# Reordered attention step schedule with a later V projection, and the expert slot loops unrolled by eight with early expert-index loads

A Trainium2 kernel in raw Bass, reviewed for correctness before it was run.

## The reference

~~~python
import numpy as np
import jax
import jax.numpy as jnp
def _softmax(x, axis=-1):
    return jax.nn.softmax(x, axis=axis)
def _gelu(x):
    return jax.nn.gelu(x, approximate=True)
def _silu(x):
    return jax.nn.silu(x)
def _sigmoid(x):
    return jax.nn.sigmoid(x)
def _layernorm(x, axis=-1, eps=1e-05):
    m = jnp.mean(x, axis=axis, keepdims=True)
    v = jnp.var(x, axis=axis, keepdims=True)
    return (x - m) / jnp.sqrt(v + eps)
def _scatter_add(tgt, idx, src, axis=0):
    return tgt.at[idx].add(src)
def _segment_sum(src, seg, n):
    return jax.ops.segment_sum(src, seg, n)
kernel_name = 'mk_prb_d1_jaxref_r8_cf0fcd'
def setup_inputs(seed: int=0):
    np.random.seed(seed)
    _w = jnp.asarray
    def _L0_attn_setup():
        import jax, jax.numpy as jnp
        import numpy as np
        N_HEAD = 16
        NEG_INF = jnp.finfo(jnp.float32).min
        key = jax.random.key(seed)
        k1, k2, k3, k4 = jax.random.split(key, 4)
        B, T, C = (4, 256, 128)
        x = jax.random.normal(k1, (B, T, C), dtype=jnp.float32)
        w_attn = jax.random.normal(k2, (C, 3 * C), dtype=jnp.float32) * C ** (-0.5)
        w_proj = jax.random.normal(k3, (C, C), dtype=jnp.float32) * C ** (-0.5)
        decay_raw = jax.random.normal(k4, (N_HEAD,), dtype=jnp.float32)
        return {'x': x, 'w_attn': w_attn, 'w_proj': w_proj, 'decay_raw': decay_raw}
    _L0_attn_in = _L0_attn_setup()
    def _L0_ffn_setup():
        import jax, jax.numpy as jnp
        import numpy as np
        B, T, D = (2, 256, 128)
        E, DFF, TOPK = (8, 512, 2)
        TEMPERATURE = 1.0
        key = jax.random.key(seed)
        k_x, k_w1, k_w2, k_r = jax.random.split(key, 4)
        x = jax.random.normal(k_x, (B, T, D), dtype=jnp.float32)
        W1 = jax.random.normal(k_w1, (E, DFF, D), dtype=jnp.float32) * 0.02
        W2 = jax.random.normal(k_w2, (E, D, DFF), dtype=jnp.float32) * 0.02
        Wr = jax.random.normal(k_r, (E, D), dtype=jnp.float32) * 0.02
        return {'x': x, 'W1': W1, 'W2': W2, 'Wr': Wr}
    _L0_ffn_in = _L0_ffn_setup()
    _d = {'L0_attn_x': _L0_attn_in['x'], 'L0_attn_w_attn': _L0_attn_in['w_attn'], 'L0_attn_w_proj': _L0_attn_in['w_proj'], 'L0_attn_decay_raw': _L0_attn_in['decay_raw'], 'L0_ffn_W1': _L0_ffn_in['W1'], 'L0_ffn_W2': _L0_ffn_in['W2'], 'L0_ffn_Wr': _L0_ffn_in['Wr']}
    _x0 = _d['L0_attn_x']
    _d['L0_attn_x'] = jax.random.normal(jax.random.fold_in(jax.random.key(seed), 1), (8, 512, 128), dtype=_x0.dtype)
    del _x0
    return _d
def reference(L0_attn_x, L0_attn_w_attn, L0_attn_w_proj, L0_attn_decay_raw, L0_ffn_W1, L0_ffn_W2, L0_ffn_Wr):
    def _L0_attn_ref(x, w_attn, w_proj, decay_raw):
        import jax, jax.numpy as jnp
        import numpy as np
        N_HEAD = 16
        NEG_INF = jnp.finfo(jnp.float32).min
        B, T, C = x.shape
        H = N_HEAD
        D = C // H
        qkv = x @ w_attn
        q, k, v = jnp.split(qkv, 3, axis=-1)
        q = q.reshape(B, T, H, D).transpose(0, 2, 1, 3)
        k = k.reshape(B, T, H, D).transpose(0, 2, 1, 3)
        v = v.reshape(B, T, H, D).transpose(0, 2, 1, 3)
        idx = jnp.arange(T)
        causal = jnp.where(idx[None, :] > idx[:, None], NEG_INF, 0.0).astype(jnp.float32)
        decay = jax.nn.softplus(decay_raw)
        dist = jnp.maximum(idx[:, None] - idx[None, :], 0).astype(jnp.float32)
        log1p_dist = jnp.log1p(dist)
        logw = -jnp.log1p(decay[:, None, None] * log1p_dist)
        attn_mask = causal[None, :, :] + logw
        scores = jnp.einsum('bhqd,bhkd->bhqk', q, k) * (1.0 / jnp.sqrt(jnp.float32(D)))
        scores = scores + attn_mask[None]
        att = jax.nn.softmax(scores, axis=-1)
        y = jnp.einsum('bhqk,bhkd->bhqd', att, v)
        y = y.transpose(0, 2, 1, 3).reshape(B, T, C)
        return y @ w_proj
    def _L0_ffn_ref(x, W1, W2, Wr):
        import jax, jax.numpy as jnp
        import numpy as np
        B, T, D = (2, 256, 128)
        E, DFF, TOPK = (8, 512, 2)
        TEMPERATURE = 1.0
        logits = jnp.einsum('btd,ed->bte', x, Wr)
        probs = jax.nn.softmax(logits / TEMPERATURE, axis=-1)
        topk_vals, topk_idx = jax.lax.top_k(probs, TOPK)
        router_weights = topk_vals / topk_vals.sum(-1, keepdims=True)
        one_hot = jax.nn.one_hot(topk_idx, E, dtype=x.dtype)
        gate = jnp.einsum('btk,btke->bte', router_weights, one_hot)
        h = jax.nn.silu(jnp.einsum('btd,efd->btef', x, W1))
        y = jnp.einsum('btef,edf->bted', h, W2)
        out = jnp.einsum('bte,bted->btd', gate, y)
        return out
    x = L0_attn_x
    xn = _layernorm(x, axis=-1)
    x = x + _L0_attn_ref(xn, L0_attn_w_attn, L0_attn_w_proj, L0_attn_decay_raw) + _L0_ffn_ref(xn, L0_ffn_W1, L0_ffn_W2, L0_ffn_Wr)
    return x
_drawn_inputs = setup_inputs
def setup_inputs(seed=0):
    import zlib
    import numpy as np
    out = dict(_drawn_inputs(seed))
    spreads = {}
    factors = {}
    for name, (base, spread) in spreads.items():
        noise = np.random.default_rng([zlib.crc32(name.encode()), seed]).standard_normal(out[name].shape)
        drawn = base * np.exp(spread * noise) if base else spread * noise
        out[name] = jnp.asarray(drawn.astype(out[name].dtype))
    for name, factor in factors.items():
        out[name] = (out[name] * factor).astype(out[name].dtype)
    return out
~~~

## The kernel before

This version passed the check below.

Parts that the change does not touch are left out, as marked.

~~~python
from contextlib import ExitStack
import concourse.bass as bass
from concourse import mybir
F32 = mybir.dt.float32
F32R = mybir.dt.float32r
I32 = mybir.dt.int32
U32 = mybir.dt.uint32
BF16 = mybir.dt.bfloat16
ALU = mybir.AluOpType
ACT = mybir.ActivationFunctionType
AX = mybir.AxisListType
P = 128
BATCH, SEQ, C = 8, 512, 128
HEADS = 16
HD = C // HEADS
QUADS = 4
QROWS = P // QUADS
GROUPS = HEADS // QUADS
NGROUP = BATCH * GROUPS
TILES = SEQ // P
NTILE = BATCH * TILES
EXPERTS, DFF = 8, 512
FT = DFF // P
EPS = 1e-5
SCALE = float(HD) ** -0.5
NEG = -3.0e38
ROW_HI, ROW_LO, ROW_HI2 = 8, 16, 24
P1_UNITS = 10
P2_UNITS = 5
DVE_UNITS = (4,)
POOL_UNITS = (0, 1, 2, 3)
P1_ALL, P2_ALL = P1_UNITS * NGROUP, P2_UNITS * NGROUP
TOPK = 2
SLOTS_USED = (BATCH * SEQ * TOPK + EXPERTS * (P - 1)) // P
SLOTS = -(-SLOTS_USED // 4) * 4
ROW = C + 2
NOWHERE = 1 << 20
PICKS_STEP, GAP_STEP = 12, 13
TWO23 = 8388608.0
LOOP_FIRST, LOOP_SLOTS, LOOP_TIMES = 5, 8, 3
LAST_SLOT = NGROUP + 5
def slot_steps(n):
    steps = []
    def step(kind, index, limit, *more):
        if 0 <= index < limit:
            steps.append((kind, index - n, *more))
    def per_batch(kind, phase):
        if (n - phase) % GROUPS == 0:
            b = (n - phase) // GROUPS
            if 0 <= b < BATCH and b >= {"XT": 2, "QA": 1, "KA": 1, "V": 1}.get(kind, 0):
                steps.append((kind, b * GROUPS - n))
    step("HL", n - 1, NGROUP)
    step("P1", n, NGROUP, 0, 2)
    step("P2", n - 2, NGROUP, 0)
    step("Q", n + 1, NGROUP)
    step("PV", n - 3, NGROUP, 0)
    step("P1", n, NGROUP, 2, 4)
    step("P2", n - 2, NGROUP, 1)
    step("K", n + 1, NGROUP)
    step("PV", n - 3, NGROUP, 1)
    step("P1", n, NGROUP, 4, 6)
    step("P2", n - 2, NGROUP, 2)
    step("MT", n - 1, NGROUP)
    step("PV", n - 3, NGROUP, 2)
    per_batch("XT", -3)
    per_batch("QA", -2)
    step("P1", n, NGROUP, 6, 8)
    step("P2", n - 2, NGROUP, 3)
    step("NT", n - 4, NGROUP)
    step("PV", n - 3, NGROUP, 3)
    per_batch("KA", -2)
    step("P1", n, NGROUP, 8, 10)
    step("P2", n - 2, NGROUP, 4)
    per_batch("V", -2)
    per_batch("YT", 7)
    per_batch("PJ", 8)
    return steps
PROLOGUE = [("QA", 0), ("KA", 0), ("V", 0), ("Q", 0), ("K", 0)]
MISC_KINDS = ("QA", "KA", "V", "Q", "K", "MT", "NT", "YT", "PJ")
SECOND_PICK_SLOT = 3
START_ORDER = [*range(2, BATCH), 0, 1]
def misc_uses():
    uses = {}
    for kind, d in PROLOGUE:
        if kind in MISC_KINDS:
            uses[kind, d] = len(uses)
    for n in range(LAST_SLOT):
        for kind, d, *_ in slot_steps(n):
            if kind in MISC_KINDS:
                uses[kind, n + d] = len(uses)
    return uses
MISC = misc_uses()
MISC_PERIOD = MISC["MT", 8 + 8] - MISC["MT", 8]
class At:
    def __init__(self, i, c):
        if isinstance(i, int):
            self.i, self.c, self.looped = 0, LOOP_SLOTS * i + c, False
        else:
            self.i, self.c, self.looped = i, c, True
    def groups(self, per, more=0):
        k = per * self.c + more
        return self.i * (per * LOOP_SLOTS) + k if self.looped else k
    def batches(self, per, more=0):
        k = per * (self.c // GROUPS) + more
        return self.i * (per * LOOP_SLOTS // GROUPS) + k if self.looped else k
    def misc(self, kind, more=0):
        k = MISC[kind, self.c] + more
        return self.i * MISC_PERIOD + k if self.looped else k
    def misc_before(self, kind, groups, more=0):
        k = MISC[kind, self.c - groups] + more
        return self.i * MISC_PERIOD + k if self.looped else k
    def first(self):
        return not self.looped and self.c == 0
    @property
    def g(self):
        return self.c % GROUPS
    def ring(self, size):
        return self.c % size
    @property
    def parity(self):
        return self.c // GROUPS % 2
def run_slots(eng, steps):
    def slot(i, c, n):
        for kind, d, *more in slot_steps(n):
            if kind in steps:
# ... lines 126 to 137 left out
def build(nc, x_in, w_attn, w_proj, decay_raw, w1t, w2t, wrt, out):
    with ExitStack() as ctx:
        def sb(name, shape, dt=F32):
            return ctx.enter_context(nc.sbuf_tensor(name, shape, dt))
        def sem(name):
            return ctx.enter_context(nc.semaphore(name))
        xt_dram = nc.dram_tensor("xt_dram", (BATCH - 2, P, SEQ), F32).ap()
        rows_dram = nc.dram_tensor("rows_dram", (SLOTS * P, ROW), F32).ap()
        picked_dram = nc.dram_tensor("picked_dram", (BATCH * SEQ * TOPK, C), F32).ap()
        ps1 = ctx.enter_context(nc.psum_tensor("ps1", [P, 2, 512], F32))
        ps2 = ctx.enter_context(nc.psum_tensor("ps2", [P, 2, 2, 512], F32))
        psO = ctx.enter_context(nc.psum_tensor("psO", [P, 512], F32))
        psM = ctx.enter_context(nc.psum_tensor("psM", [P, 512], F32))
# ... lines 151 to 310 left out
        N_POOL_CONSTS = 4
        with nc.Block() as block:
            @block.sync
            def _(sp):
                def x_rows(b):
                    return x_in[b].rearrange("(t p) c -> p t c", p=P)
                sp.dma_start(x_all[:, 0:TILES, :], x_rows(0)).then_inc(x_loaded, 16)
                sp.dma_start(w_qkv[:], w_attn).then_inc(consts_dma, 16)
# ... lines 319 to 324 left out
                sp.wait_ge(slot_table, 2)
                sp.dma_start(rows_dram.rearrange("(s p) c -> p s c", p=P),
                             empty_row[:].rearrange("p (s c) -> p s c", s=1).broadcast_to([P, SLOTS, ROW])
                             ).then_inc(filled, 16)
                for n, b in enumerate(START_ORDER[:-2]):
# ... lines 330 to 338 left out
                def xt_step(at):
                    for stored in xt_stored:
                        sp.wait_ge(stored, 16 * (BATCH // 2 - 1))
                    sp.wait_ge(misc_free, at.misc_before("K", GROUPS + 1, 1))
                    sp.dma_start(xt[:, at.parity, :], xt_dram[bass.ds(at.batches(1, -2), 1)].rearrange("b p s -> p (b s)")
                                 ).then_inc(xt_loaded, 16)
                run_slots(sp, {"K": k_step, "XT": xt_step})
                sp.wait_ge(pool_probs, len(POOL_UNITS) * NGROUP)
                sp.wait_ge(dve_probs, NGROUP)
                sp.dma_start(w1, w1t).then_inc(experts_dma, 16)
                sp.dma_start(w2.rearrange("p (f c) -> p f c", c=C), w2t.rearrange("e (f p) c -> p (e f) c", p=P)
                             ).then_inc(experts_dma, 16)
                def load_rows(i, j):
                    sp.dma_start(slot_rows[j][:], rows_dram[bass.ds(i * (4 * P) + j * P, P), :]
                                 ).then_inc(rows_loaded[j], 16)
                sp.wait_ge(rows_sent, 16 * NTILE * TOPK)
                for j in range(4):
                    load_rows(0, j)
                with sp.Fori(1, SLOTS // 4) as i:
                    for j in range(4):
                        sp.wait_ge(y_sent[j], i * 16)
                        load_rows(i, j)
                for j in range(4):
                    sp.wait_ge(y_sent[j], 16 * (SLOTS // 4))
                for b in range(BATCH):
                    sp.dma_start(picked[:, b * TILES:(b + 1) * TILES].rearrange("p t k c -> p t (k c)"),
                                 picked_dram.rearrange("(b t p k) c -> b p t (k c)", b=BATCH, t=TILES, k=TOPK)[b]
                                 ).then_inc(picked_loaded[b], 16)
                for b in range(BATCH):
                    sp.wait_ge(summed, 2 * b + 2)
                    sp.dma_start(out[b].rearrange("(t p) c -> p t c", p=P),
                                 x_all[:, b * TILES:(b + 1) * TILES, :]).then_inc(out_stored, 16)
                sp.wait_ge(out_stored, 16 * BATCH)
                sp.wait_ge(xt_loaded, 16 * (BATCH - 2))
            @block.gpsimd
            def _(pool):
                nc.gpsimd.memset(ident[:], 1.0).then_inc(pool_consts, 1)
                nc.gpsimd.memset(mask_q[:], 0.0).then_inc(pool_consts, 1)
                nc.gpsimd.memset(mask_k[:], 0.0).then_inc(pool_consts, 1)
                nc.gpsimd.memset(minus_half[:], -0.5).then_inc(pool_consts, 1)
                nc.gpsimd.memset(ones[:], 1.0).then_inc(pool_consts, 1)
                nc.gpsimd.memset(empty_row[:], 0.0).then_inc(slot_table, 1)
                pool.wait_ge(slot_table, 1)
                nc.gpsimd.iota(empty_row[:, 0:1].bitcast(I32), pattern=[[0, 1]], base=NOWHERE, channel_multiplier=1
                               ).then_inc(slot_table, 1)
                pool.wait_ge(pool_consts, 5)
                nc.gpsimd.affine_select(out=ident[:], in_=ident[:], compare_op=ALU.is_equal, fill=0.0, base=0,
                                        pattern=[[-1, P]], channel_multiplier=1).then_inc(ident_ready, 1)
                nc.gpsimd.affine_select(out=mask_q[:], in_=mask_q[:], compare_op=ALU.is_ge, fill=NEG, base=0,
# ... lines 388 to 390 left out
                nc.gpsimd.iota(dist[:], pattern=[[1, SEQ]], base=0, channel_multiplier=-1,
                               allow_small_or_imprecise_dtypes=True).then_inc(ident_ready, 1)
                nc.gpsimd.iota(rank[:], pattern=[[-1, EXPERTS]], base=EXPERTS, channel_multiplier=0,
                               allow_small_or_imprecise_dtypes=True).then_inc(ident_ready, 1)
                pool.wait_ge(ident_ready, 1)
                nc.gpsimd.tensor_copy(ident_bf[:], ident[:]).then_inc(ident_ready, 1)
                nc.gpsimd.affine_select(out=before[:], in_=ones[:], compare_op=ALU.is_ge, fill=0.0, base=-1,
                                        pattern=[[1, P]], channel_multiplier=-1).then_inc(ident_ready, 1)
                nc.gpsimd.iota(slot_no[:], pattern=[[1, SLOTS]], base=0, channel_multiplier=0,
                               allow_small_or_imprecise_dtypes=True).then_inc(slot_table, 1)
                for k in range(TOPK):
                    nc.gpsimd.iota(row_ids[:, k, :], pattern=[[TOPK * P, NTILE]], base=k, channel_multiplier=TOPK
                                   ).then_inc(slot_table, 1)
                for t in k_heads:
                    nc.gpsimd.memset(t[:].bitcast(F32), 0.0).then_inc(zeroed, 1)
                pool.wait_ge(var_ready, 3)
                nc.gpsimd.tensor_tensor(rstd[:], var_eps[:], minus_half[:], ALU.pow).then_inc(rstd_ready, 1)
                for g in range(GROUPS):
                    pool.wait_ge(wdist_ready, g + 1)
                    w = wdist[:, g * QUADS:(g + 1) * QUADS, 0:P]
                    nc.gpsimd.affine_select(out=w, in_=w, compare_op=ALU.is_ge, fill=0.0, base=0,
                                            pattern=[[0, QUADS], [1, P]], channel_multiplier=-1
                                            ).then_inc(wdist_causal, 1)
                def send_rows(pick):
                    pool.wait_ge(rows_ready, pick + 1)
                    for t in range(NTILE):
                        nc.gpsimd.indirect_dma_start(
                            out=rows_dram, out_offset=bass.IndirectOffsetOnAxis(
                                ap=places[:, pick, t:t + 1].bitcast(U32), axis=0),
                            in_=xn_all[:, t, :], in_offset=None).then_inc(rows_sent, 16)
                pool.wait_ge(filled, 16)
                send_rows(0)
                send_rows(1)
                def p2_step(at, w):
                    if w not in POOL_UNITS:
                        return
                    if not at.looped and at.c < GROUPS:
                        pool.wait_ge(wdist_causal, at.c + 1)
                    pool.wait_ge(exp_ready, at.groups(P2_UNITS, w + 1))
                    apply_decay(nc.gpsimd, at, w).then_inc(pool_probs, 1)
                run_slots(pool, {"P2": p2_step})
                def slot(i, j):
                    s = i * 4 + j
                    pool.wait_ge(y_ready, s + 1)
                    nc.gpsimd.nop(nofuse=True)
                    nc.gpsimd.indirect_dma_start(
                        out=picked_dram, out_offset=bass.IndirectOffsetOnAxis(
                            ap=slot_rows[j][:, 0:1].bitcast(U32), axis=0),
                        in_=slot_y[j], in_offset=None, bounds_check=last_row, oob_is_err=False
                    ).then_inc(y_sent[j], 16)
                last_row = nc.gpsimd.to_reg(BATCH * SEQ * TOPK - 1)
                with pool.Fori(0, SLOTS // 4) as i:
                    for j in range(4):
                        slot(i, j)
            @block.scalar
            def _(act):
                act.wait_ge(dve_init, 2)
                nc.scalar.activation(dec_exp[:], dec_abs[:], ACT.Exp, scale=-1.0).then_inc(act_init, 1)
                act.wait_ge(act_init, 1)
                nc.scalar.activation(dec_log[:], dec_exp[:], ACT.Ln, bias=1.0).then_inc(act_init, 1)
                act.wait_ge(dve_init, 3)
                nc.scalar.activation(log_dist[:], dist[:], ACT.Ln, bias=1.0).then_inc(act_init, 1)
                act.wait_ge(act_init, 3)
                act.wait_ge(decay_ready, 1)
                for h in range(HEADS):
                    last = nc.scalar.activation(wdist[:, h, :], log_dist[:], ACT.Ln, bias=1.0, scale=decay[:, h:h + 1])
                last.then_inc(wdist_log, 1)
                act.wait_ge(wdist_log, 1)
                for g in range(GROUPS):
                    w = wdist[:, g * QUADS:(g + 1) * QUADS, :]
                    nc.scalar.activation(w, w, ACT.Exp, scale=-1.0).then_inc(wdist_ready, 1)
                act.wait_ge(row_masks, 1)
                for n, b in enumerate(START_ORDER):
                    act.wait_ge(start_xt_full, n + 1)
                    if n >= 2:
                        act.wait_ge(xt_stored[b % 2], 16 * (n // 2))
                    nc.scalar.activation(xt[:, b % 2, :], ps1[:, n % 2], ACT.Copy).then_inc(start_xt_ready, 1)
                act.wait_ge(logits_full, 1)
                nc.scalar.activation(logits[:], psM[:, 0:NTILE * EXPERTS], ACT.Copy).then_inc(logits_ready, 1)
                act.wait_ge(gates_step, GAP_STEP)
                nc.scalar.activation(gap_exp[:], gap_exp[:], ACT.Exp).then_inc(gap_ready, 1)
                def hi_step(kind, hi):
                    def step(at):
                        act.wait_ge(misc_full, at.misc(kind, 1))
                        nc.scalar.activation(hi[:], psM[:], ACT.Copy).then_inc(hi_ready, 1)
                    return step
                def q_step(at):
                    act.wait_ge(misc_full, at.misc("Q", 1))
                    nc.scalar.activation(q_rows[:, at.ring(4), :], psM[:], ACT.Copy).then_inc(misc_free, 1)
                def k_step(at):
                    act.wait_ge(misc_full, at.misc("K", 1))
                    nc.scalar.activation(k_rows[:, at.ring(2), :], psM[:], ACT.Identity,
                                         bias=one_row_k[:, 0:1]).then_inc(misc_free, 1)
                def v_step(at):
                    act.wait_ge(misc_full, at.misc("V", 1))
                    nc.scalar.activation(values[:, at.parity, :, :, 0:HD],
                                         psM[:].rearrange("p (t h d) -> p t h d", t=TILES, h=HEADS),
                                         ACT.Copy).then_inc(misc_free, 1)
                def p2_step(at, w):
                    act.wait_ge(p2_full, at.groups(P2_UNITS, w + 1))
                    nc.scalar.activation(probs[:, at.ring(2), w, :],
                                         ps2[:, (at.c * P2_UNITS + w) % 2].rearrange("p a b -> p (a b)"),
                                         ACT.Exp).then_inc(exp_ready, 1)
                def pv_step(at, chunk):
                    if chunk == 3:
                        act.wait_ge(pv_full, at.groups(1, 1))
                        nc.scalar.activation(o_rows[:, at.ring(2), :], psO[:], ACT.Copy).then_inc(o_ready, 1)
                def yt_step(at):
                    act.wait_ge(misc_full, at.misc("YT", 1))
                    nc.scalar.activation(yt[:], psM[:], ACT.Copy).then_inc(misc_free, 1)
                run_slots(act, {"QA": hi_step("QA", q_hi), "KA": hi_step("KA", k_hi), "Q": q_step, "K": k_step,
                                "V": v_step, "P2": p2_step, "PV": pv_step, "YT": yt_step})
                def slot(i, j):
                    s = i * 4 + j
                    act.wait_ge(up_full, s + 1)
                    nc.scalar.activation(hidden[:, j % 2], ps1[:, j % 2], ACT.Silu).then_inc(hidden_ready, 1)
                with act.Fori(0, SLOTS // 4) as i:
                    for j in range(4):
                        slot(i, j)
            @block.vector
            def _(dve):
                nc.vector.memset(values[:], 0.0).then_inc(dve_init, 1)
                dve.wait_ge(consts_dma, 16 * 4)
                nc.vector.tensor_scalar(dec_neg[:], decay_in[:], -1.0, None, ALU.mult).then_inc(row_masks_step, 1)
                dve.wait_ge(row_masks_step, 1)
                nc.vector.tensor_tensor(dec_abs[:], decay_in[:], dec_neg[:], ALU.max).then_inc(dve_init, 1)
                dve.wait_ge(ident_ready, 6)
                nc.vector.tensor_scalar(dist[:], dist[:], 0.0, None, ALU.max).then_inc(dve_init, 1)
                cols = ident[:].rearrange("p (q r) -> p q r", q=QUADS)
                nc.vector.tensor_reduce(one_row_k[:], cols[:, :, 0:2], AX.XY, ALU.add).then_inc(row_masks, 1)
                for t in (q_hi_to, q_lo_to, k_hi_to, k_lo_to):
# ... lines 522 to 526 left out
                for t, first in ((q_hi_to, ROW_HI), (q_hi_to, ROW_HI2), (q_lo_to, ROW_LO),
                                 (k_hi_to, ROW_HI), (k_hi_to, ROW_LO), (k_lo_to, ROW_HI2)):
                    nc.vector.tensor_copy(t[:].rearrange("p g (q r) -> p (g q) r", q=QUADS)[:, :, first:first + HD],
                                          ident[:].rearrange("p (h d) -> p h d", h=HEADS)).then_inc(w_rows_ready, 1)
                nc.vector.tensor_scalar(w_q[:], w_qkv[:, 0:C], SCALE, None, ALU.mult).then_inc(w_rows_ready, 1)
                dve.wait_ge(act_init, 2)
                nc.vector.scalar_tensor_tensor(out=decay[:], in0=decay_in[:], scalar=0.0, in1=dec_log[:],
# ... lines 534 to 544 left out
                dve.wait_ge(var_ready, 1)
                v.tensor_scalar(mean[:], mean[:], 0.5, None, ALU.mult)
                v.tensor_tensor(between[:], between[:], between[:], ALU.mult)
                v.tensor_scalar(var_eps[:], var_eps[:], 1.0 / C, EPS, ALU.mult, ALU.add).then_inc(var_ready, 1)
# ... lines 549 to 620 left out
                set_rows(0, gate1)
                def spread(t, axis, n):
                    return t.rearrange("p (a b) -> p a b", **{axis: 1}).broadcast_to([P, SLOTS, EXPERTS])
                step(v.tensor_tensor(past[:], spread(slot_no[:], "b", SLOTS), spread(ends[:], "a", EXPERTS), ALU.is_ge))
                step(v.tensor_reduce(slot_expert[:], past[:], AX.X, ALU.add))
                step(v.tensor_scalar(slot_expert[:], slot_expert[:], EXPERTS - 1.0, float(DFF), ALU.min, ALU.mult))
                v.tensor_copy(expert_at[:], slot_expert[:]).then_inc(slot_table, 1)
                def lo_step(number, hi, lo):
                    def step(at):
                        dve.wait_ge(hi_ready, at.batches(2, number))
                        nc.vector.tensor_tensor(lo[:], psM[:], hi[:].bitcast(F32), ALU.subtract).then_inc(misc_free, 1)
                    return step
                def p1_step(at, u0, u1):
# ... lines 634 to 653 left out
                def hl_step(at):
                    if not at.looped and at.c == SECOND_PICK_SLOT - 1:
                        send_second()
                    dve.wait_ge(p1_free, at.groups(P1_UNITS, P1_UNITS))
# ... lines 658 to 663 left out
                def mt_step(at):
                    dve.wait_ge(misc_full, at.misc("MT", 1))
                    q = q_rows[:, at.ring(4), :]
                    nc.vector.tensor_tensor(q, psM[:], q.bitcast(F32), ALU.add).then_inc(misc_free, 1)
                def p2_step(at, w):
                    if w in DVE_UNITS:
                        if not at.looped and at.c < GROUPS:
                            dve.wait_ge(wdist_causal, at.c + 1)
                        dve.wait_ge(exp_ready, at.groups(P2_UNITS, 5))
                        apply_decay(nc.vector, at, 4).then_inc(dve_probs, 1)
                def nt_step(at):
                    dve.wait_ge(misc_full, at.misc("NT", 1))
                    o = psM[:].rearrange("p (t q r) -> p t q r", t=TILES, q=QUADS)
                    nc.vector.reciprocal(rden[:], o[:, :, :, HD]).then_inc(den_ready, 1)
                    dve.wait_ge(den_ready, at.groups(1, 1))
# ... lines 679 to 681 left out
                        o[:, :, :, 0:HD],
                        rden[:].rearrange("p t (q a) -> p t q a", a=1).broadcast_to([P, TILES, QUADS, HD]),
                        ALU.mult).then_inc(misc_free, 1)
                def pj_step(at):
                    dve.wait_ge(misc_full, at.misc("PJ", 1))
                    x = x_all[:, bass.ds(at.batches(TILES), TILES), :]
                    nc.vector.tensor_tensor(x, psM[:].rearrange("p (t c) -> p t c", t=TILES), x,
                                            ALU.add).then_inc(misc_free, 1)
                run_slots(dve, {"QA": lo_step(1, q_hi, q_lo), "KA": lo_step(2, k_hi, k_lo),
                                "P1": p1_step, "HL": hl_step, "MT": mt_step, "P2": p2_step, "NT": nt_step,
                                "PJ": pj_step})
                def token_copy(i, j):
                    dve.wait_ge(slot_xt_full, i * 4 + j + 1)
                    v.tensor_copy(slot_xt[:, j % 2], psM[:, 0:P]).then_inc(slot_xt_ready, 1)
                def slot(i, j, last=False):
                    s = i * 4 + j
                    dve.wait_ge(turned_full, s + 1)
                    v.tensor_copy(hidden_t[:, j % 2], ps2[:, 0, j % 2]).then_inc(turned_ready, 1)
                    if not (last and j >= 2):
                        token_copy(i, j + 2)
                    dve.wait_ge(down_full, s + 1)
                    v.tensor_scalar(slot_y[j], ps2[:, 1, j % 2, 0:C], slot_rows[j][:, 1:2], None,
                                    ALU.mult).then_inc(y_ready, 1)
                token_copy(0, 0)
                token_copy(0, 1)
                with dve.Fori(0, SLOTS // 4 - 1) as i:
                    for j in range(4):
                        slot(i, j)
                for j in range(4):
                    slot(SLOTS // 4 - 1, j, last=True)
                for b in range(BATCH):
                    x = x_all[:, b * TILES:(b + 1) * TILES, :]
                    dve.wait_ge(picked_loaded[b], 16)
                    for k in range(TOPK):
                        v.tensor_tensor(x, x, picked[:, b * TILES:(b + 1) * TILES, k, :], ALU.add).then_inc(summed, 1)
                        dve.wait_ge(summed, TOPK * b + k + 1)
            @block.tensor
            def _(pe):
                pe.wait_ge(ident_ready, 7)
                pe.wait_ge(w_rows_ready, 7)
                mm = nc.tensor.matmul
                def misc_use(at, kind):
                    if MISC[kind, at.c] or at.looped:
                        pe.wait_ge(misc_free, at.misc(kind))
                def transposes(src):
                    for t in range(TILES):
                        last = nc.tensor.transpose(psM[:, t * P:(t + 1) * P], src(t), ident[:])
                    last.then_inc(misc_full, 1)
                def start_logits(n):
                    b = START_ORDER[n]
                    pe.wait_ge(start_xt_ready, n + 1)
                    for t in range(TILES):
                        last = mm(psM[:, (b * TILES + t) * EXPERTS:(b * TILES + t + 1) * EXPERTS],
                                  xt[:, b % 2, t * P:(t + 1) * P], wr[:], start=True, stop=True)
                    return last
                for n, b in enumerate(START_ORDER):
                    pe.wait_ge(xn_ready, n + 1)
                    if n >= 2:
                        pe.wait_ge(start_xt_ready, n - 1)
                    for t in range(TILES):
                        last = nc.tensor.transpose(ps1[:, n % 2, t * P:(t + 1) * P], xn_all[:, b * TILES + t, 2:],
                                                   ident[:])
                    last.then_inc(start_xt_full, 1)
                    if n >= 1:
                        start_logits(n - 1)
                start_logits(BATCH - 1).then_inc(logits_full, 1)
                pe.wait_ge(gates_step, PICKS_STEP)
                picks = masked[:].rearrange("p t e -> p (t e)")
                mm(psO[:, 0:256], before[:], picks, start=True, stop=True)
                mm(psO[:, 256:512], ones[:], picks, start=True, stop=True).then_inc(counts_full, 1)
                def all_heads_step(kind, w):
                    def step(at):
                        misc_use(at, kind)
                        if kind == "QA" and (at.looped or at.c >= 2 * GROUPS):
                            pe.wait_ge(xt_loaded, at.batches(16, -16))
                        mm(psM[:], w, xt[:, at.parity, :], start=True, stop=True).then_inc(misc_full, 1)
                    return step
                def v_step(at):
# ... lines 760 to 764 left out
                def rows_step(kind, hi_to, hi, lo_to, lo):
                    def step(at):
                        misc_use(at, kind)
                        mm(psM[:], hi_to[:, at.g, :], hi[:], start=True, stop=False)
                        mm(psM[:], lo_to[:, at.g, :], lo[:], start=False, stop=True).then_inc(misc_full, 1)
                    return step
                def p1_step(at, u0, u1):
# ... lines 772 to 798 left out
                def p2_step(at, w):
                    q = q_rows[:, at.ring(4), :]
                    k = k_heads[at.ring(4)]
                    if w == 0:
                        pe.wait_ge(misc_free, at.misc("MT", 1))
                    if at.looped or at.c * P2_UNITS + w >= 2:
                        pe.wait_ge(exp_ready, at.groups(P2_UNITS, w - 1))
# ... lines 806 to 820 left out
                def pv_step(at, chunk):
                    if chunk == 0 and (at.looped or at.c > 0):
                        pe.wait_ge(o_ready, at.groups(1))
                    if chunk == 3:
# ... lines 825 to 840 left out
                def yt_step(at):
                    misc_use(at, "YT")
                    transposes(lambda t: y[:, at.parity, t, :])
                def pj_step(at):
                    misc_use(at, "PJ")
                    for t in range(TILES):
                        last = mm(psM[:, t * C:(t + 1) * C], yt[:, t * P:(t + 1) * P], wo[:], start=True, stop=True)
                    last.then_inc(misc_full, 1)
                run_slots(pe, {"QA": all_heads_step("QA", w_q[:]), "KA": all_heads_step("KA", w_qkv[:, C:2 * C]),
                               "V": v_step, "Q": rows_step("Q", q_hi_to, q_hi, q_lo_to, q_lo),
                               "K": rows_step("K", k_hi_to, k_hi, k_lo_to, k_lo), "P1": p1_step, "MT": mt_step, "P2": p2_step,
                               "PV": pv_step, "NT": nt_step, "YT": yt_step, "PJ": pj_step})
                pe.wait_ge(experts_dma, 32)
                pe.wait_ge(slot_table, 6)
                pe.wait_ge(misc_free, len(MISC))
                pe.wait_ge(exp_ready, P2_ALL)
                pe.wait_ge(p1_free, P1_ALL)
                def positive(s, less):
                    return not isinstance(s, int) or s - less >= 0
                def expert_start(i, j):
                    return nc.tensor.value_load(expert_at[0:1, bass.ds(i * 4 + j, 1)], min_val=0,
                                                max_val=(EXPERTS - 1) * DFF)
                def turn_tokens(i, j):
                    s = i * 4 + j
                    pe.wait_ge(rows_loaded[j % 4], (i + j // 4) * 16 + 16)
                    if positive(s, 1):
                        pe.wait_ge(slot_xt_ready, s)
                    nc.tensor.transpose(psM[:, 0:P], slot_rows[j % 4][:, 2:], ident[:]).then_inc(slot_xt_full, 1)
                def up(i, j):
                    s = i * 4 + j
                    at = expert_start(i, j)
                    pe.wait_ge(slot_xt_ready, s + 1)
                    if positive(s, 2):
                        pe.wait_ge(hidden_ready, s - 1)
                    mm(ps1[:, j % 2], slot_xt[:, j % 2], w1[:, bass.ds(at, DFF)], start=True, stop=True
                       ).then_inc(up_full, 1)
                def turn_hidden(i, j):
                    s = i * 4 + j
                    pe.wait_ge(hidden_ready, s + 1)
                    if positive(s, 2):
                        pe.wait_ge(turned_ready, s - 1)
                    for f in range(FT):
                        last = nc.tensor.transpose(ps2[:, 0, j % 2, f * P:(f + 1) * P],
                                                   hidden[:, j % 2, f * P:(f + 1) * P], ident[:])
                    last.then_inc(turned_full, 1)
                def down(i, j, at):
                    s = i * 4 + j
                    pe.wait_ge(turned_ready, s + 1)
                    if positive(s, 2):
                        pe.wait_ge(y_ready, s - 1)
                    for f in range(FT):
                        last = mm(ps2[:, 1, j % 2, 0:C], hidden_t[:, j % 2, f * P:(f + 1) * P],
                                  w2[:, bass.ds(at + f * C, C)], start=(f == 0), stop=(f == FT - 1))
                    last.then_inc(down_full, 1)
                def four_slots(i, last):
                    for j in range(4):
                        turn_hidden(i, j)
                        if not (last and j == 3):
                            up(i, j + 1)
                        if not (last and j >= 2):
                            turn_tokens(i, j + 2)
                        at = expert_start(i, j)
                        down(i, j, at)
                turn_tokens(0, 0)
                turn_tokens(0, 1)
                up(0, 0)
                four_slots(0, False)
                with pe.Fori(1, SLOTS // 4 - 1) as i:
                    four_slots(i, False)
                four_slots(SLOTS // 4 - 1, True)
def kernel(L0_attn_x, L0_attn_w_attn, L0_attn_w_proj, L0_attn_decay_raw, L0_ffn_W1, L0_ffn_W2, L0_ffn_Wr):
    import numpy as np
    import concourse.bacc as bacc
    from concourse.bass_utils import run_bass_kernel_spmd
    nc = bacc.Bacc("TRN2", target_bir_lowering=False, num_devices=1)
    arrays = {
        "x": np.asarray(L0_attn_x),
        "w_attn": np.asarray(L0_attn_w_attn),
        "w_proj": np.asarray(L0_attn_w_proj),
        "decay_raw": np.asarray(L0_attn_decay_raw),
        "w1t": np.asarray(L0_ffn_W1).transpose(2, 0, 1).reshape(C, EXPERTS * DFF),
        "w2t": np.asarray(L0_ffn_W2).transpose(0, 2, 1),
# ... lines 923 to 925 left out
    args = [nc.dram_tensor(k, v.shape, mybir.dt.from_np(v.dtype), kind="ExternalInput").ap() for k, v in arrays.items()]
    out = nc.dram_tensor("out", (BATCH, SEQ, C), F32, kind="ExternalOutput").ap()
    build(nc, *args, out)
    return run_bass_kernel_spmd(nc, [arrays], core_ids=[0]).results[0]["out"]
~~~

## The change

The change spreads the shared-PSUM steps (QA, KA, V, K, MT, NT, YT) more evenly over each attention slot. It also takes the first V projection out of the prologue, so the pipeline starts sooner and PE waits less on `misc_free`. In the expert phase the loop bodies of PE, DVE, ACT and Pool now cover eight slots instead of four, over the same ring of four row buffers, which halves their loop back-edges. PE loads each slot's expert offset one slot ahead and uses that value for both the up and the down matmuls, except that the first slot of each eight is loaded again for its down matmul.

~~~diff
--- before.py
+++ after.py
@@ -31,9 +31,12 @@
 POOL_UNITS = (0, 1, 2, 3)
 P1_ALL, P2_ALL = P1_UNITS * NGROUP, P2_UNITS * NGROUP
 TOPK = 2
 SLOTS_USED = (BATCH * SEQ * TOPK + EXPERTS * (P - 1)) // P
-SLOTS = -(-SLOTS_USED // 4) * 4
+SLOTS_UNROLL = 8
+SLOT_LOOPS = -(-SLOTS_USED // SLOTS_UNROLL)
+SLOTS = SLOT_LOOPS * SLOTS_UNROLL
+RING = 4
 ROW = C + 2
 NOWHERE = 1 << 20
 PICKS_STEP, GAP_STEP = 12, 13
 TWO23 = 8388608.0
@@ -46,37 +49,37 @@
             steps.append((kind, index - n, *more))
     def per_batch(kind, phase):
         if (n - phase) % GROUPS == 0:
             b = (n - phase) // GROUPS
-            if 0 <= b < BATCH and b >= {"XT": 2, "QA": 1, "KA": 1, "V": 1}.get(kind, 0):
+            if 0 <= b < BATCH and b >= {"XT": 2, "QA": 1, "KA": 1}.get(kind, 0):
                 steps.append((kind, b * GROUPS - n))
     step("HL", n - 1, NGROUP)
     step("P1", n, NGROUP, 0, 2)
     step("P2", n - 2, NGROUP, 0)
     step("Q", n + 1, NGROUP)
     step("PV", n - 3, NGROUP, 0)
     step("P1", n, NGROUP, 2, 4)
     step("P2", n - 2, NGROUP, 1)
-    step("K", n + 1, NGROUP)
+    per_batch("QA", -2)
+    per_batch("KA", -1)
+    per_batch("YT", 8)
     step("PV", n - 3, NGROUP, 1)
     step("P1", n, NGROUP, 4, 6)
     step("P2", n - 2, NGROUP, 2)
-    step("MT", n - 1, NGROUP)
+    step("K", n + 1, NGROUP)
     step("PV", n - 3, NGROUP, 2)
     per_batch("XT", -3)
-    per_batch("QA", -2)
     step("P1", n, NGROUP, 6, 8)
     step("P2", n - 2, NGROUP, 3)
+    step("MT", n - 1, NGROUP)
+    step("PV", n - 3, NGROUP, 3)
+    step("P1", n, NGROUP, 8, 10)
     step("NT", n - 4, NGROUP)
-    step("PV", n - 3, NGROUP, 3)
-    per_batch("KA", -2)
-    step("P1", n, NGROUP, 8, 10)
     step("P2", n - 2, NGROUP, 4)
-    per_batch("V", -2)
-    per_batch("YT", 7)
     per_batch("PJ", 8)
+    per_batch("V", 1)
     return steps
-PROLOGUE = [("QA", 0), ("KA", 0), ("V", 0), ("Q", 0), ("K", 0)]
+PROLOGUE = [("QA", 0), ("KA", 0), ("Q", 0), ("K", 0)]
 MISC_KINDS = ("QA", "KA", "V", "Q", "K", "MT", "NT", "YT", "PJ")
 SECOND_PICK_SLOT = 3
 START_ORDER = [*range(2, BATCH), 0, 1]
 def misc_uses():
@@ -348,19 +351,19 @@
                 sp.dma_start(w1, w1t).then_inc(experts_dma, 16)
                 sp.dma_start(w2.rearrange("p (f c) -> p f c", c=C), w2t.rearrange("e (f p) c -> p (e f) c", p=P)
                              ).then_inc(experts_dma, 16)
                 def load_rows(i, j):
-                    sp.dma_start(slot_rows[j][:], rows_dram[bass.ds(i * (4 * P) + j * P, P), :]
+                    sp.dma_start(slot_rows[j][:], rows_dram[bass.ds(i * (RING * P) + j * P, P), :]
                                  ).then_inc(rows_loaded[j], 16)
                 sp.wait_ge(rows_sent, 16 * NTILE * TOPK)
                 for j in range(4):
                     load_rows(0, j)
-                with sp.Fori(1, SLOTS // 4) as i:
-                    for j in range(4):
+                with sp.Fori(1, SLOTS // RING) as i:
+                    for j in range(RING):
                         sp.wait_ge(y_sent[j], i * 16)
                         load_rows(i, j)
                 for j in range(4):
-                    sp.wait_ge(y_sent[j], 16 * (SLOTS // 4))
+                    sp.wait_ge(y_sent[j], 16 * (SLOTS // RING))
                 for b in range(BATCH):
                     sp.dma_start(picked[:, b * TILES:(b + 1) * TILES].rearrange("p t k c -> p t (k c)"),
                                  picked_dram.rearrange("(b t p k) c -> b p t (k c)", b=BATCH, t=TILES, k=TOPK)[b]
                                  ).then_inc(picked_loaded[b], 16)
@@ -429,19 +432,19 @@
                     pool.wait_ge(exp_ready, at.groups(P2_UNITS, w + 1))
                     apply_decay(nc.gpsimd, at, w).then_inc(pool_probs, 1)
                 run_slots(pool, {"P2": p2_step})
                 def slot(i, j):
-                    s = i * 4 + j
+                    s = i * SLOTS_UNROLL + j
                     pool.wait_ge(y_ready, s + 1)
                     nc.gpsimd.nop(nofuse=True)
                     nc.gpsimd.indirect_dma_start(
                         out=picked_dram, out_offset=bass.IndirectOffsetOnAxis(
-                            ap=slot_rows[j][:, 0:1].bitcast(U32), axis=0),
-                        in_=slot_y[j], in_offset=None, bounds_check=last_row, oob_is_err=False
-                    ).then_inc(y_sent[j], 16)
+                            ap=slot_rows[j % RING][:, 0:1].bitcast(U32), axis=0),
+                        in_=slot_y[j % RING], in_offset=None, bounds_check=last_row, oob_is_err=False
+                    ).then_inc(y_sent[j % RING], 16)
                 last_row = nc.gpsimd.to_reg(BATCH * SEQ * TOPK - 1)
-                with pool.Fori(0, SLOTS // 4) as i:
-                    for j in range(4):
+                with pool.Fori(0, SLOT_LOOPS) as i:
+                    for j in range(SLOTS_UNROLL):
                         slot(i, j)
             @block.scalar
             def _(act):
                 act.wait_ge(dve_init, 2)
@@ -500,13 +503,13 @@
                     nc.scalar.activation(yt[:], psM[:], ACT.Copy).then_inc(misc_free, 1)
                 run_slots(act, {"QA": hi_step("QA", q_hi), "KA": hi_step("KA", k_hi), "Q": q_step, "K": k_step,
                                 "V": v_step, "P2": p2_step, "PV": pv_step, "YT": yt_step})
                 def slot(i, j):
-                    s = i * 4 + j
+                    s = i * SLOTS_UNROLL + j
                     act.wait_ge(up_full, s + 1)
                     nc.scalar.activation(hidden[:, j % 2], ps1[:, j % 2], ACT.Silu).then_inc(hidden_ready, 1)
-                with act.Fori(0, SLOTS // 4) as i:
-                    for j in range(4):
+                with act.Fori(0, SLOT_LOOPS) as i:
+                    for j in range(SLOTS_UNROLL):
                         slot(i, j)
             @block.vector
             def _(dve):
                 nc.vector.memset(values[:], 0.0).then_inc(dve_init, 1)
@@ -690,26 +693,26 @@
                 run_slots(dve, {"QA": lo_step(1, q_hi, q_lo), "KA": lo_step(2, k_hi, k_lo),
                                 "P1": p1_step, "HL": hl_step, "MT": mt_step, "P2": p2_step, "NT": nt_step,
                                 "PJ": pj_step})
                 def token_copy(i, j):
-                    dve.wait_ge(slot_xt_full, i * 4 + j + 1)
+                    dve.wait_ge(slot_xt_full, i * SLOTS_UNROLL + j + 1)
                     v.tensor_copy(slot_xt[:, j % 2], psM[:, 0:P]).then_inc(slot_xt_ready, 1)
                 def slot(i, j, last=False):
-                    s = i * 4 + j
+                    s = i * SLOTS_UNROLL + j
                     dve.wait_ge(turned_full, s + 1)
                     v.tensor_copy(hidden_t[:, j % 2], ps2[:, 0, j % 2]).then_inc(turned_ready, 1)
-                    if not (last and j >= 2):
+                    if not (last and j >= SLOTS_UNROLL - 2):
                         token_copy(i, j + 2)
                     dve.wait_ge(down_full, s + 1)
-                    v.tensor_scalar(slot_y[j], ps2[:, 1, j % 2, 0:C], slot_rows[j][:, 1:2], None,
+                    v.tensor_scalar(slot_y[j % RING], ps2[:, 1, j % 2, 0:C], slot_rows[j % RING][:, 1:2], None,
                                     ALU.mult).then_inc(y_ready, 1)
                 token_copy(0, 0)
                 token_copy(0, 1)
-                with dve.Fori(0, SLOTS // 4 - 1) as i:
-                    for j in range(4):
+                with dve.Fori(0, SLOT_LOOPS - 1) as i:
+                    for j in range(SLOTS_UNROLL):
                         slot(i, j)
-                for j in range(4):
-                    slot(SLOTS // 4 - 1, j, last=True)
+                for j in range(SLOTS_UNROLL):
+                    slot(SLOT_LOOPS - 1, j, last=True)
                 for b in range(BATCH):
                     x = x_all[:, b * TILES:(b + 1) * TILES, :]
                     dve.wait_ge(picked_loaded[b], 16)
                     for k in range(TOPK):
@@ -857,58 +860,61 @@
                 pe.wait_ge(p1_free, P1_ALL)
                 def positive(s, less):
                     return not isinstance(s, int) or s - less >= 0
                 def expert_start(i, j):
-                    return nc.tensor.value_load(expert_at[0:1, bass.ds(i * 4 + j, 1)], min_val=0,
+                    return nc.tensor.value_load(expert_at[0:1, bass.ds(i * SLOTS_UNROLL + j, 1)], min_val=0,
                                                 max_val=(EXPERTS - 1) * DFF)
                 def turn_tokens(i, j):
-                    s = i * 4 + j
-                    pe.wait_ge(rows_loaded[j % 4], (i + j // 4) * 16 + 16)
+                    s = i * SLOTS_UNROLL + j
+                    pe.wait_ge(rows_loaded[j % RING], i * (SLOTS_UNROLL // RING * 16) + (j // RING + 1) * 16)
                     if positive(s, 1):
                         pe.wait_ge(slot_xt_ready, s)
-                    nc.tensor.transpose(psM[:, 0:P], slot_rows[j % 4][:, 2:], ident[:]).then_inc(slot_xt_full, 1)
-                def up(i, j):
-                    s = i * 4 + j
-                    at = expert_start(i, j)
+                    nc.tensor.transpose(psM[:, 0:P], slot_rows[j % RING][:, 2:], ident[:]).then_inc(slot_xt_full, 1)
+                def up(i, j, at):
+                    s = i * SLOTS_UNROLL + j
                     pe.wait_ge(slot_xt_ready, s + 1)
                     if positive(s, 2):
                         pe.wait_ge(hidden_ready, s - 1)
                     mm(ps1[:, j % 2], slot_xt[:, j % 2], w1[:, bass.ds(at, DFF)], start=True, stop=True
                        ).then_inc(up_full, 1)
                 def turn_hidden(i, j):
-                    s = i * 4 + j
+                    s = i * SLOTS_UNROLL + j
                     pe.wait_ge(hidden_ready, s + 1)
                     if positive(s, 2):
                         pe.wait_ge(turned_ready, s - 1)
                     for f in range(FT):
                         last = nc.tensor.transpose(ps2[:, 0, j % 2, f * P:(f + 1) * P],
                                                    hidden[:, j % 2, f * P:(f + 1) * P], ident[:])
                     last.then_inc(turned_full, 1)
                 def down(i, j, at):
-                    s = i * 4 + j
+                    s = i * SLOTS_UNROLL + j
                     pe.wait_ge(turned_ready, s + 1)
                     if positive(s, 2):
                         pe.wait_ge(y_ready, s - 1)
                     for f in range(FT):
                         last = mm(ps2[:, 1, j % 2, 0:C], hidden_t[:, j % 2, f * P:(f + 1) * P],
                                   w2[:, bass.ds(at + f * C, C)], start=(f == 0), stop=(f == FT - 1))
                     last.then_inc(down_full, 1)
-                def four_slots(i, last):
-                    for j in range(4):
+                def slots(i, last):
+                    at = expert_start(i, 0)
+                    for j in range(SLOTS_UNROLL):
+                        more = not (last and j == SLOTS_UNROLL - 1)
+                        if more:
+                            at_next = expert_start(i, j + 1)
                         turn_hidden(i, j)
-                        if not (last and j == 3):
-                            up(i, j + 1)
-                        if not (last and j >= 2):
+                        if more:
+                            up(i, j + 1, at_next)
+                        if not (last and j >= SLOTS_UNROLL - 2):
                             turn_tokens(i, j + 2)
-                        at = expert_start(i, j)
                         down(i, j, at)
+                        at = at_next
                 turn_tokens(0, 0)
                 turn_tokens(0, 1)
-                up(0, 0)
-                four_slots(0, False)
-                with pe.Fori(1, SLOTS // 4 - 1) as i:
-                    four_slots(i, False)
-                four_slots(SLOTS // 4 - 1, True)
+                up(0, 0, expert_start(0, 0))
+                slots(0, False)
+                with pe.Fori(1, SLOT_LOOPS - 1) as i:
+                    slots(i, False)
+                slots(SLOT_LOOPS - 1, True)
 def kernel(L0_attn_x, L0_attn_w_attn, L0_attn_w_proj, L0_attn_decay_raw, L0_ffn_W1, L0_ffn_W2, L0_ffn_Wr):
     import numpy as np
     import concourse.bacc as bacc
     from concourse.bass_utils import run_bass_kernel_spmd
~~~

## The check

The check is the build for the chip, then a run in the instruction-level simulator with its race detector on. The run must end, and the outputs must be finite and agree with the reference within bounds. The ways it can end:

A. it passes
B. a data race: two accesses to the same memory (SBUF, PSUM or DRAM) that nothing orders, a PSUM bank conflict among them
C. a semaphore race: a wait that different increments can meet, or an increment or clear that is not ordered with a wait and can change what the wait sees
D. deadlock or hang: instructions wait on each other for ever, whether the build finds the cycle, the simulator stops, or the run times out
E. NaN or inf turns up in an output or on the way
F. wrong values: finite, but they differ from the reference by more than the check allows
G. a read of memory that was never written or still holds another tile's data, or an access out of bounds
H. the build refuses the kernel: no space, an operand or instruction that the hardware rules do not allow, or a check of the builder such as low-precision accumulation
I. the chip stops the program with an error

## The review, before the run

**Order of the psM steps.** Every engine walks the same `slot_steps`, and `MISC` is rebuilt from it. `misc_use` makes each use of `psM` wait until all earlier uses are freed, so the uses stay serial. The remaining risks are single-buffered operands and the looped count formula.

**q_hi/q_lo and k_hi/k_lo.**
- QA(b+1) runs in slot 4b+2, after `step("Q", n + 1, NGROUP)` has issued Q(4b+3), the last reader of the old data. Q(4b+4) is in slot 4b+3.
- KA(b+1) runs in slot 4b+3, ahead of K(4b+4) in that slot. K(4b+3) was one slot earlier.
- `hi_ready` still alternates QA, KA, so `at.batches(2, number)` holds.

**xt against the later V.** This is the place of least trust.
- V(b) now reads `xt[:, at.parity]` in slot 4b+1. XT(b+2) overwrites that half after `at.misc_before("K", GROUPS + 1, 1)`, which names K(4b+3) in slot 4b+2.
- V(b) is the last step of slot 4b+1, so it is freed before that count. The guard is now tight but correct: V(0) in slot 1 against K(3) in slot 2, and V(1) in slot 5 against K(7) in slot 6.

**values.**
- V(b) in slot 4b+1 precedes PV(4b) in slot 4b+3. Q(4b+3) in slot 4b+2 makes PE wait for V's free first. V(7) in slot 29 is covered by Q(31) in slot 30.
- V(b) reuses the half last read by PV(4b-5) in slot 4b-2. PE order and `misc_full` protect it.

**y, yt and o_rows.**
- YT(b) in slot 4b+8 follows NT(4b+3) in slot 4b+7. PJ(b) follows in the same slot, and YT(7) and PJ(7) fall in slot 36, inside `range(LAST_SLOT)`.
- NT now follows PV chunk 3. NT(n-4) and PV(n-3) use different `o_rows` halves.

**Looped counts.** Slots 5..28 run as three trips of eight.
- Each trip holds eight each of Q, K, MT and NT, and two each of QA, KA, V, YT and PJ. That is 42 uses, and `MISC_PERIOD` is also 42.
- Slots 5..12, 13..20 and 21..28 match: QA 6/10, KA 7/11, V 5/9, YT and PJ 8/12, and so on.
- References back before slot 5 are inexact in trips i≥1, but on the safe side. MT(3) to MT(11) is 41 uses, so P2 in slot 13 also waits for NT(8) of slot 12.
- K(3) to K(11) is 38 uses, so XT(4) waits up to KA(3) of slot 11. All of these are issued earlier, so no cycle forms. No reference undershoots.

**q_rows and k_heads rings.** Q(n+1) reuses the place of P2(n-3), finished in slot n-1. K moves later within its slot only, and MT(n-1) still precedes P2(n-1) in the next slot. The left-out `k_step` and `p1_step` bodies keep the same slot distances.

**Second-pick send.** Pool blocks in `send_rows(1)` until DVE reaches HL(2) in slot 3. Nothing DVE needs before that point depends on Pool's decay work.

**Expert loops.**
- `SLOTS_USED` is 71, `SLOT_LOOPS` is 9 and `SLOTS` stays 72.
- PE covers i = 0, 1..7, 8. DVE covers 0..7 plus 8. ACT and Pool cover nine trips. SP covers 18 groups of four.
- `rows_loaded[j % RING]` waits for 32i + 16(j//4 + 1), which is exact, including j+2 = 8 and 9 (32i + 48).
- `slot_y` and `slot_rows` reuse still passes through `y_sent`, the SP reload, `rows_loaded`, `slot_xt_full` and `down_full`.
- The j%2 banks are unchanged because eight is even.

**Expert offsets.**
- `at` and `at_next` are now live together, which is new for this kernel. Each comes from its own `value_load`, so `down` should keep its own value. If one register were shared, the wrong expert's weights would be used.
- The largest index in the loop is 7·8+8 = 64. On the final trip `at_next` is already bound when `at = at_next` runs.
- `pe.wait_ge(slot_table, 6)` orders all of these loads after `expert_at` is written.

**Numerics, shapes and dtypes** are untouched.

Chances: A 0.88, B 0.04, C 0.01, D 0.03, E 0.005, F 0.02, G 0.005, H 0.01, I 0.00.

Forecast: A.

## The result

The version passed the check.

## An earlier try

An earlier version of this change deadlocked:

~~~text
DeadlockException: Deadlock detected!
simulate(): machine quiescent with 13 timeline(s) still parked — deadlock:
  core 0 I-113: parked on SemWait { wait: SyncWait { sync_type: semaphore, id: 114, ant_name: Some("misc_free"), wait_mode: sem_ge_reg, wait_value: None, wait_reg: Some("SP_tmp_110") }, receive_overhead_ns: 0 }
  core 0 I-1757: parked on SemWait { wait: SyncWait { sync_type: semaphore, id: 117, ant_name: Some("p1_full"), wait_mode: sem_ge_reg, wait_value: None, wait_reg: Some("DVE_tmp_1754") }, receive_overhead_ns: 7 }
  core 0 I-1758: parked on DeviceAcquire { device: Engine { engine: DVE, component: WAIT_STAGE }, role: OTHER, parts: DeviceParts { mask: 65535, mode: 0 } }
  core 0 I-1760: parked on DeviceAcquire { device: Engine { engine: DVE, component: WAIT_STAGE }, role: OTHER, parts: DeviceParts { mask: 65535, mode: 0 } }
  core 0 I-3169: parked on DeviceAcquire { device: Engine { engine: PE, component: WAIT_STAGE }, role: OTHER, parts: DeviceParts { mask: 65535, mode: 0 } }
[cut]
~~~

From that version to this one:

~~~diff
--- before.py
+++ after.py
@@ -35,19 +35,19 @@
 SLOTS_UNROLL = 8
 SLOT_LOOPS = -(-SLOTS_USED // SLOTS_UNROLL)
 SLOTS = SLOT_LOOPS * SLOTS_UNROLL
 RING = 4
 ROW = C + 2
 NOWHERE = 1 << 20
 PICKS_STEP, GAP_STEP = 12, 13
 TWO23 = 8388608.0
 LOOP_FIRST, LOOP_SLOTS, LOOP_TIMES = 5, 8, 3
-LAST_SLOT = NGROUP + 6
+LAST_SLOT = NGROUP + 5
 def slot_steps(n):
     steps = []
     def step(kind, index, limit, *more):
         if 0 <= index < limit:
             steps.append((kind, index - n, *more))
     def per_batch(kind, phase):
         if (n - phase) % GROUPS == 0:
             b = (n - phase) // GROUPS
             if 0 <= b < BATCH and b >= {"XT": 2, "QA": 1, "KA": 1}.get(kind, 0):
@@ -56,32 +56,32 @@
     step("P1", n, NGROUP, 0, 2)
     step("P2", n - 2, NGROUP, 0)
     step("Q", n + 1, NGROUP)
     step("PV", n - 3, NGROUP, 0)
     step("P1", n, NGROUP, 2, 4)
     step("P2", n - 2, NGROUP, 1)
     per_batch("QA", -2)
     per_batch("KA", -1)
     per_batch("YT", 8)
-    per_batch("PJ", 9)
     step("PV", n - 3, NGROUP, 1)
     step("P1", n, NGROUP, 4, 6)
     step("P2", n - 2, NGROUP, 2)
     step("K", n + 1, NGROUP)
     step("PV", n - 3, NGROUP, 2)
     per_batch("XT", -3)
     step("P1", n, NGROUP, 6, 8)
     step("P2", n - 2, NGROUP, 3)
     step("MT", n - 1, NGROUP)
     step("PV", n - 3, NGROUP, 3)
     step("P1", n, NGROUP, 8, 10)
     step("NT", n - 4, NGROUP)
     step("P2", n - 2, NGROUP, 4)
+    per_batch("PJ", 8)
     per_batch("V", 1)
     return steps
 PROLOGUE = [("QA", 0), ("KA", 0), ("Q", 0), ("K", 0)]
 MISC_KINDS = ("QA", "KA", "V", "Q", "K", "MT", "NT", "YT", "PJ")
 SECOND_PICK_SLOT = 3
 START_ORDER = [*range(2, BATCH), 0, 1]
 def misc_uses():
     uses = {}
     for kind, d in PROLOGUE:
~~~

## Which parts matter

Each of these was run through the same check:

- the change without its part at lines 59 to 352 (from `step("K", n + 1, NGROUP)`) of the kernel before: passed the check
- the change without its part at lines 357 to 433 (from `with sp.Fori(1, SLOTS // 4) as i:`) of the kernel before: failed with a data race ("RaceCondition: Single-core race (core 0) / READ(slot_rows2) without proper synchronization with prior op WRITE(slot_rows2) that updates rows_loaded2 to 48, but this READ only waited on rows_loaded2 >= 32. The prior op is SDMA packets on HWDGE queue of SP (qSPDynamicHW) engines 0,1,2,3,4,5,6,7,8,9,10,11,12,13,14,15 (#158 on engine 0). / Prior Instruction I-239 :  SP DMACopy out=[dt.float32@slot_rows2_set:[[130, 128], [1, 130]], R64[SP_bcreg0_lo:SP_bcreg0_hi]] in=[dt.float32@rows_dram_set:R[SP_tmp_237][[130, 128], [1, 130]], R64[SP_bcreg0_lo:SP_bcreg0_hi]]")

## Why

**Pool's scatter wait, decided by a run.** The scatter reads `slot_rows[j % RING]` and `slot_y[j % RING]` behind `pool.wait_ge(y_ready, s + 1)`, now with `s = i * SLOTS_UNROLL + j`.

The run without lines 357 to 433 keeps `s = i * 4 + j` on Pool under the new nine trips of eight. That part's SP loop has the same numbers either way, since `RING` is 4.
- Slot 10 (i = 1, j = 2) then waits for 7 where 11 is needed. Pool's own order adds only the wait for 8 from slot 7.
- Before its eighth `y_ready`, DVE has run `token_copy` for slots 8 and 9, so rings 0 and 1 are known loaded to 48. Ring 2 is known only to 32, from slot 6.
- The message says just that: the write "updates rows_loaded2 to 48, but this READ only waited on rows_loaded2 >= 32". It does not name the reader; the counts fit Pool's slot 10.

With the factor 8 the wait is 11, and slot 10's own load is implied.

**The loop window, where the earlier try decides.** `LOOP_FIRST, LOOP_SLOTS, LOOP_TIMES = 5, 8, 3` makes slots 5..12 stand for 13..20 and 21..28. A per-batch step must therefore occur twice in 5..12: QA 6/10, KA 7/11, V 5/9, YT and PJ 8/12. With the eight each of Q, K, MT and NT that gives 42 uses, equal to `MISC_PERIOD`.

The earlier try had `per_batch("PJ", 9)`. PJ(0) then falls in slot 9, but slot 5 has none, while slots 13 and 21 need PJ(1) and PJ(3). If the body is built from slots 5..12, a trip makes 41 uses while the waits advance by 42.
- In code order, PE's Q comes before `step("P1", n, NGROUP, 2, 4)` and would stop in the second trip, one `misc_free` short. The missing free belongs to a PJ that the body does not contain.
- DVE's next P1 would then wait on `p1_full` behind that Q, and SP would stop on `misc_free`, in its K step (whose body is left out) or in a later XT.

The parked SP and DVE waits fit this, both with register values. PE's own semaphore wait is not among the lines printed.

**`xt` against the later V.** V(0) closes slot 1. XT(2) waits for `at.misc_before("K", GROUPS + 1, 1)`, which is K(3) in slot 2, and K, through `misc_use`, is issued only after every earlier `psM` use is freed. V one slot later, after K(3), would leave V(0) outside that count (not run).

The looped form is exact or late: K(3) to K(11) is 38 uses against 42, and K(7) to K(15) is exactly 42.

**`values`.** V(b) ends slot 4b+1. Q(4b+3) in slot 4b+2 waits for its free before PE reaches PV(4b) in slot 4b+3.

**Ring counts.** `rows_loaded` is awaited at `i * (SLOTS_UNROLL // RING * 16) + (j // RING + 1) * 16`. For j + 2 = 8 this gives 32i + 48, the first load of the next trip. Keeping the old factor `i * 16` would under-wait (not run).

**Expert offsets.** `at_next` is loaded before `turn_hidden`, and `down` still uses `at`. Rebinding `at` before `down` would fetch the next slot's weights (not run).

**The expert half stands alone.** Without lines 59 to 352 the kernel passes. The changed V bound is then harmless, because `per_batch("V", -2)` would place V(0) at slot -2. The expert change does not depend on the reorder.

**Not settled.** The body of `run_slots` is left out. The move of PJ and the change of `LAST_SLOT` were undone together, so no run isolates PJ's phase. No speed gain is shown.

## On a chip

No run on a chip is shown, so neither correctness nor the intended saving on hardware is established. The row loads do keep what the Trainium skill's page "DMA: Bandwidth & Descriptors" asks, one semaphore per in-flight buffer: `rows_loaded[j]` and `y_sent[j]` are per ring place, and SP reloads a place only after its scatter's full count.

## The review in hindsight

The forecast was right. The step that decided it was the window count: "Each trip holds eight each of Q, K, MT and NT, and two each of QA, KA, V, YT and PJ. That is 42 uses, and `MISC_PERIOD` is also 42", checked with the slot pairs of each kind. Applied to the earlier try, that count finds 41 uses against 42, which fits its deadlock. The two inexact references that the review names, 41 and 38 uses, were also worked out correctly, with the later use each one waits for.

There is one real gap. The expert-loop part counts `rows_loaded` exactly but says of Pool only that it covers nine trips. It never puts numbers into `pool.wait_ge(y_ready, s + 1)`, though the ablated run shows that this factor alone separates a pass from a data race. The place it trusted least, `xt` against V, is closed by numbers in the review itself. The margin that an earlier version lost was, as far as the counts and its message show, PJ's place at the edge of the loop window.

## What to carry to other kernels

When an unroll factor changes, recompute every semaphore target built from the trip number on every engine. Here one engine left with the old, smaller factor under-waited from the second trip on, and the race detector showed it through a load count one ring turn short.
When a rolled loop stands for a window of a schedule, check that each periodic step occurs in the first window as often as in the later ones, and that uses per trip equal the period added to the waits.
A step moved by one slot can fall off the edge of that window.
